# A change to a kernel

A Trainium2 kernel in raw Bass. Each change is traced through the code before it is run; then its result is given, and at the end why.

## The inputs

From the reference program:

~~~python
kernel_name = 'mk_rec_standalone_d1_rec_r8_4cb43b'
~~~

The reference program's inputs, by name, type and shape:

~~~text
r_inputs: float32 [2048, 51, 128]
L0_rec_gru_W: float32 [128, 384]
L0_rec_gru_U: float32 [128, 384]
L0_rec_gru_b: float32 [2, 384]
L0_rec_att_W1: float32 [512, 128]
L0_rec_att_b1: float32 [128]
L0_rec_att_W2: float32 [128, 64]
L0_rec_att_b2: float32 [64]
L0_rec_att_W3: float32 [64, 1]
L0_rec_att_b3: float32 [1]
L0_rec_au_Wu: float32 [128, 128]
L0_rec_au_bu: float32 [128]
L0_rec_au_Uu: float32 [128, 128]
L0_rec_au_Wr: float32 [128, 128]
L0_rec_au_br: float32 [128]
L0_rec_au_Ur: float32 [128, 128]
L0_rec_au_Wc: float32 [128, 128]
L0_rec_au_bc: float32 [128]
L0_rec_au_Uc: float32 [128, 128]
L0_rec_bn_gamma: float32 [256]
L0_rec_bn_beta: float32 [256]
L0_rec_bn_mean: float32 [256]
L0_rec_bn_var: float32 [256]
L0_rec_d_W1: float32 [256, 256]
L0_rec_d_b1: float32 [256]
L0_rec_d_W2: float32 [256, 128]
L0_rec_d_b2: float32 [128]
L0_rec_f_W: float32 [128, 1]
L0_rec_f_b: float32 [1]
~~~

## The kernel

This version passes the check below. Parts that the changes do not touch are left out, as marked.

~~~python
from contextlib import ExitStack
import concourse.bass as bass
from concourse import mybir
ALU = mybir.AluOpType
ACT = mybir.ActivationFunctionType
F32 = mybir.dt.float32
F16 = mybir.dt.float16
I32 = mybir.dt.int32
P = 128
H = P // 2
CH = 512
NC = 4
LEAKY = 0.0003
BN_EPS = 0.001
RSQRT_MAGIC = float(0x5F3759DF)
NEWTON = 4
B_XH, B_A1, B_HH, B_R, B_A2, B_GHH, B_Z, B_GXH = range(8)
B_SCORE, B_GR, B_GU = B_R, B_R, B_Z
B_PAIR = (B_XH, B_A2)
B_R0, B_Z0, B_XH0 = (B_R, B_A2), (B_Z, B_GHH), (B_XH, B_HH)
B_NEWS = (B_GXH, B_A1, B_XH, B_A2)
B_HC = B_GHH
B_D1 = ((B_HH, B_A1), (B_R, B_A2), (B_Z, B_GHH), (B_HH, B_A1))
B_D2, B_F = (B_XH, B_GXH), (B_R, B_A2)
W_Z, W_R, W_H, U_Z, U_R, U_H, A_HS, A_HN, A_2, GW_U, GW_R, GW_C, GU_U, GU_R, GU_C = range(15)
NW = 15
def columns(widths):
    at, out = 0, {}
    for name, n in widths:
        out[name] = slice(at, at + n)
        at += n
    return out, at
PACK_GRU, N_GRU = columns([("W", 3 * P), ("b", 6)])
PACK_STATE, N_STATE = columns([("U", 3 * P)])
PACK_ATT, N_ATT = columns([("W1b", P), ("W1c", P), ("W1a_W1d", 2 * P), ("W2", H), ("w3_row", H), ("w3", 1),
                           ("b1", 1), ("b2", 1), ("b3", 1)])
PACK_REST, N_REST = columns([("gated", 6 * P), ("b_gated", 3), ("gamma", 2), ("beta", 2), ("mean", 2), ("var", 2),
                             ("D1", 4 * P), ("D2", 2 * P), ("F", 1), ("b_d1", 2), ("b_d2", 1), ("b_f", 1)])
def rec_kernel(nc, xs, pack_gru, pack_state, pack_att, pack_rest, out):
    T = xs.shape[0] - 1
    NB = xs.shape[2]
    assert NB == NC * CH and xs.shape[1] == P
    ITEMS = NC * T
    LAG = 10
    HIST = 3 * NC
    LOOP_LO = 4 * NC
    LOOP_HI = ITEMS - NC
    LAST = ITEMS + LAG + 1
    TILED = 5
    SCORED = TILED + NC
    FIRST_SCORED = SCORED - 1
    EARLY = LAG + NC
    LOW_DVE = 2
    WARM = 10
    SPLIT_X, SPLIT_G = LAG - 2, LAG + 2
    assert (LOOP_HI - LOOP_LO) % HIST == 0
    def has(item):
        return 0 <= item < ITEMS
    def pairs_of(low):
        return low % NC == TILED % NC and has(low - TILED)
    def score_of(low):
        return low in (FIRST_SCORED, LAST_SCORED) or (low % NC == SCORED % NC and NC <= low - SCORED < ITEMS - NC)
    def paired(n):
        return n - (TILED - NC)
    def scored(n):
        if isinstance(n, int) and n in (FIRST_SCORED, LAST_SCORED):
            return NC if n == FIRST_SCORED else ITEMS
        return n - (SCORED - NC)
    def att_bank(item):
        return B_GXH if isinstance(item, int) and item < 2 * NC and item % 2 == 0 else B_A1
    LAST_SCORED = ITEMS - NC + SCORED - 2
    with ExitStack() as ctx:
        def sb(name, shape, dt=F32):
            return ctx.enter_context(nc.sbuf_tensor(name, shape, dt))
        def sem(name):
            return ctx.enter_context(nc.semaphore(name))
        p_gru = sb("p_gru", [P, N_GRU])
        p_state = sb("p_state", [P, N_STATE])
        p_att = sb("p_att", [P, N_ATT])
        p_rest = sb("p_rest", [P, N_REST])
        w_hi = sb("w_hi", [P, NW, P], F16)
        w_lo = sb("w_lo", [P, NW, P], F16)
        w2_scaled = sb("w2_scaled", [P, H])
        w1_news = sb("w1_news", [P, P])
        w3_abs = sb("w3_abs", [P, H])
        w3_col = sb("w3_col", [P, 4])
        w3_pair = sb("w3_pair", [P, H], F16)
        b_att2 = sb("b_att2", [P, 1])
# ... lines 89 to 118 left out
        score_rows = nc.dram_tensor("score_rows", (NC, CH), F32, kind="Internal").ap()
# ... lines 120 to 129 left out
        ps = ctx.enter_context(nc.psum_tensor("ps", [P, 8, CH], F32))
# ... lines 131 to 140 left out
        prep = sem("prep")
        b_ready = sem("b_ready")
        gru_half, gru_split = sem("gru_half"), sem("gru_split")
        state_half, state_split = sem("state_half"), sem("state_split")
        att_half, att_split = sem("att_half"), sem("att_split")
        w2_half, w2_split = sem("w2_half"), sem("w2_split")
        gated_half, gated_split = sem("gated_half"), sem("gated_split")
        bn_ready = sem("bn_ready")
        news_pe, c_ready = sem("news_pe"), sem("c_ready")
        xhi_ready, xlo_ready = sem("xhi_ready"), sem("xlo_ready")
        r_pe, hh_pe, z_pe, xh_pe = sem("r_pe"), sem("hh_pe"), sem("z_pe"), sem("xh_pe")
        r_ready, z_ready, hc_ready = sem("r_ready"), sem("z_ready"), sem("hc_ready")
# ... lines 153 to 157 left out
        a1_pe, a1p_ready, a1hi_ready, a1lo_ready = sem("a1_pe"), sem("a1p_ready"), sem("a1hi_ready"), sem("a1lo_ready")
        a2_pe, a2p_ready = [sem(f"a2_pe{p}") for p in range(2)], [sem(f"a2p_ready{p}") for p in range(2)]
        a2hi_ready, a2lo_ready = [sem(f"a2hi_ready{p}") for p in range(2)], [sem(f"a2lo_ready{p}") for p in range(2)]
        score_pe, s_ready = sem("score_pe"), sem("s_ready")
        rows_stored, score_landed = sem("rows_stored"), sem("score_landed")
        gr_pe, ghh_pe, gxh_pe, gu_pe = sem("gr_pe"), sem("ghh_pe"), sem("gxh_pe"), sem("gu_pe")
        gr_ready, gu_ready, gc_ready = sem("gr_ready"), sem("gu_ready"), sem("gc_ready")
        gt1_ready, gt2_ready, gus_ready = sem("gt1_ready"), sem("gt2_ready"), sem("gus_ready")
        gd_ready, ge_ready, g_ready = sem("gd_ready"), sem("ge_ready"), sem("g_ready")
# ... lines 167 to 174 left out
            def load_x(step, c):
                return sp.dma_start(x32[:, c, :], xs[step, :, c * CH:(c + 1) * CH])
            def load_news(c):
                sp.dma_start(news[:, c, :], xs[T, :, c * CH:(c + 1) * CH]).then_inc(news_landed[c], 16)
# ... lines 179 to 186 left out
            def load_step(step, c):
                sp.wait_ge(xlo_ready, 4 * step + (c - 3))
                load_x(step, c).then_inc(x_landed[c], 16)
            def spread_scores(scored, used, stored):
                sp.wait_ge(s_ready, scored)
                if used is not None:
                    sp.wait_ge(gus_ready, used)
                sp.dma_start(score_rows[:, :], s_rows[0:P:P // NC, :]).then_inc(rows_stored, 16)
                sp.wait_ge(rows_stored, stored)
                sp.dma_start(score[:, :, :], score_rows.partition_broadcast(P)).then_inc(score_landed, 16)
# ... lines 197 to 225 left out
            def state_news(item, count):
                c, k = item % NC, item % 2
                if isinstance(item, int) and item < NC:
                    pool.wait_ge(news_landed[c], 16)
                pool.wait_ge(h_ready, count)
                g.tensor_tensor(hn[:, k, :], h32[:, c, :], news[:, c, :], ALU.mult).then_inc(hn_ready, 1)
            def state_news_low(item, count):
                k = item % 2
                pool.wait_ge(hnhi_ready, count)
                g.tensor_tensor(hn_lo[:, k, :], hn[:, k, :], hn_hi[:, k, :], ALU.subtract).then_inc(hnlo_ready, 1)
            def state_low(item, count):
                c = item % NC
                pool.wait_ge(hhi_ready, count)
                g.tensor_tensor(h_lo[:, item % HIST, :], h32[:, c, :], h_hi[:, item % HIST, :], ALU.subtract).then_inc(hlo_ready, 1)
            def input_low(item, count):
                c = item % NC
                pool.wait_ge(xhi_ready, count)
                g.tensor_tensor(x_lo[:, c, :], x32[:, c, :], x_hi[:, c, :], ALU.subtract).then_inc(xlo_ready, 1)
            def split_state():
                hi = w_hi[:, U_Z:U_Z + 3, :].rearrange("p k m -> p (k m)")
                lo = w_lo[:, U_Z:U_Z + 3, :].rearrange("p k m -> p (k m)")
                pool.wait_ge(state_landed, 16)
                g.tensor_copy(hi, p_state[:, :]).then_inc(state_half, 1)
                pool.wait_ge(state_half, 1)
                g.tensor_tensor(lo, p_state[:, :], hi, ALU.subtract).then_inc(state_split, 1)
            def early(low):
                if low + 2 >= NC + 2:
                    if low == NC:
                        pool.wait_ge(xlo_ready, NC + 2)
                    input_low(low + 2, low + 3)
                if has(low - LAG - 1):
                    gated_share(low - LAG - 1, low - LAG, NC)
                if has(low - 1):
                    state_news(low - 1, low)
                    state_low(low - 1, low)
                    state_news_low(low - 1, low)
            def gated_share(item, count, step_count):
                pool.wait_ge(gu_ready, count)
                pool.wait_ge(score_landed, 4 * step_count)
                g.tensor_tensor(gus[:, item % 2, :], gu[:, item % 2, :], score[:, item % NC, :], ALU.mult).then_inc(gus_ready, 1)
# ... lines 266 to 271 left out
                def at(lag):
                    return s0 + (off - lag + 1)
                def landed(lag):
                    return 4 * (s0 + (off - lag - (low - lag) % NC)) + 16
# ... lines 276 to 305 left out
        def _(act):
# ... lines 307 to 310 left out
            def reset_first(c):
                act.wait_ge(r_pe, c + 1)
                a.activation(r[:, c % 2, :], ps[:, B_R0[c % 2], :], ACT.Sigmoid, bias=b_zr[:, 1:2]).then_inc(r_ready, 1)
            def candidate_first(c):
                act.wait_ge(t2_ready, c + 1)
                a.activation(hc[:, c % 2, :], t[:, c % 2, :], ACT.Tanh, bias=b_h).then_inc(hc_ready, 1)
            def update_first(c):
                act.wait_ge(z_pe, c + 1)
                a.activation(ps[:, B_Z0[c % 2], :], ps[:, B_Z0[c % 2], :], ACT.Sigmoid, bias=b_keep[:, 0:1],
                             scale=-1.0).then_inc(z_ready, 1)
            def state_high(item, count):
                act.wait_ge(h_ready, count)
                a.activation(h_hi[:, item % HIST, :], h32[:, item % NC, :], ACT.Copy).then_inc(hhi_ready, 1)
            def state_news_high(item, count):
                act.wait_ge(hn_ready, count)
                a.activation(hn_hi[:, item % 2, :], hn[:, item % 2, :], ACT.Copy).then_inc(hnhi_ready, 1)
            def relu_1_high(item, count):
                act.wait_ge(a1p_ready, count)
                a.activation(a1_hi[:, item % NC, :], ps[:, att_bank(item), :], ACT.Relu).then_inc(a1hi_ready, 1)
            def news_part(c):
                act.wait_ge(news_pe, c + 1)
                a.activation(c_news[:, c, :], ps[:, B_NEWS[c], :], ACT.Identity,
                             bias=p_att[:, PACK_ATT["b1"]]).then_inc(c_ready, 1)
            def input_high(item, landed, freed):
                c = item % NC
                act.wait_ge(x_landed[c], landed)
                if freed is not None:
                    act.wait_ge(z_pe, freed)
                a.activation(x_hi[:, c, :], x32[:, c, :], ACT.Copy).then_inc(xhi_ready, 1)
            def first_high(c):
                input_high(c, 16, None)
            def second_high(c):
                input_high(NC + c, 32, c + 1)
            def split_gated_high(k):
                act.wait_ge(rest_landed, 16)
                hi = w_hi[:, GW_U + 3 * k:GW_U + 3 * k + 3, :].rearrange("p k m -> p (k m)")
                a.activation(hi, p_rest[:, PACK_REST["gated"]][:, 3 * k * P:(3 * k + 3) * P], ACT.Copy).then_inc(gated_half, 1)
            first_high(0)
            first_high(1)
# ... lines 350 to 358 left out
            candidate_first(1)
            state_high(0, 1)
            update_first(2)
            reset_first(3)
            candidate_first(2)
            second_high(0)
            state_news_high(0, 1)
            state_high(1, 2)
            update_first(3)
            candidate_first(3)
            act.wait_ge(att_landed, 16)
            news_part(0)
            state_high(2, 3)
            state_news_high(1, 2)
            news_part(1)
            second_high(1)
            relu_1_high(0, 1)
            news_part(2)
            act.wait_ge(a1_pe, 1)
            state_news_high(2, 3)
            second_high(2)
            def relu_2(p, count):
                act.wait_ge(a2_pe[p], count)
                a.activation(ps[:, B_PAIR[p], :], ps[:, B_PAIR[p], :], ACT.Relu, bias=b_att2[:, 0:1]).then_inc(a2p_ready[p], NC)
            def high_2(p, count):
                act.wait_ge(a2p_ready[p], count)
                a.activation(a2_hi[:, p, :], ps[:, B_PAIR[p], :], ACT.Copy).then_inc(a2hi_ready[p], NC)
            def score_rows_of(count, stored):
                act.wait_ge(score_pe, count)
                if stored is not None:
                    act.wait_ge(rows_stored, stored)
                a.activation(s_rows[:, :], ps[:, B_SCORE, :], ACT.Sigmoid,
                             bias=p_att[:, PACK_ATT["b3"]]).then_inc(s_ready, NC)
            def early(low):
                if score_of(low - 1):
                    score_rows_of(scored(low - 1), None)
                if pairs_of(low - 1):
                    relu_2(0, paired(low - 1))
                    high_2(0, paired(low - 1))
                if has(low - LAG - 1):
                    act.wait_ge(gxh_pe, low - LAG)
                    a.activation(ps[:, B_GXH, :], ps[:, B_GXH, :], ACT.Tanh, bias=b_gated[:, 2:3]).then_inc(gc_ready, 1)
                act.wait_ge(r_pe, low + 1)
                a.activation(r[:, low % 2, :], ps[:, B_R, :], ACT.Sigmoid, bias=b_zr[:, 1:2]).then_inc(r_ready, 1)
                state_high(low - 1, low)
                if pairs_of(low - 1):
                    relu_2(1, paired(low - 1))
                    high_2(1, paired(low - 1))
                if has(low - LAG):
                    act.wait_ge(gu_pe, low - LAG + 1)
                    a.activation(gu[:, (low - LAG) % 2, :], ps[:, B_GU, :], ACT.Sigmoid, bias=b_gated[:, 0:1]).then_inc(gu_ready, 1)
                if low == NC:
                    news_part(3)
                    act.wait_ge(a1_pe, 2)
                    state_news_high(3, 4)
                    relu_1_high(1, 2)
                else:
                    state_news_high(low - 1, low)
                    relu_1_high(low - 2, low - 1)
                act.wait_ge(t2_ready, low + 1)
                a.activation(ps[:, B_HC, :], t[:, low % 2, :], ACT.Tanh, bias=b_h).then_inc(hc_ready, 1)
                act.wait_ge(z_pe, low + 1)
                a.activation(ps[:, B_Z, :], ps[:, B_Z, :], ACT.Sigmoid, bias=b_zr[:, 0:1]).then_inc(z_ready, 1)
                if low == NC:
                    relu_1_high(2, 3)
                if has(low - LAG - 3):
                    act.wait_ge(g_ready, low - LAG - 2)
                    a.activation(g_hi[:, (low - LAG - 3) % NC, :], g32[:, (low - LAG - 3) % NC, :], ACT.Copy).then_inc(ghi_ready, 1)
                input_high(low + 3, 16 * ((low + 3) // NC + 1), low)
                if low == SPLIT_X:
                    split_gated_high(0)
                if low == SPLIT_G:
                    split_gated_high(1)
            def slot(s0, off):
                low = off + (s0 if isinstance(s0, int) else LOOP_LO)
                def at(lag):
                    return s0 + (off - lag + 1)
                def late(lag):
                    return s0 + (off - lag + 1 - NC)
# ... lines 438 to 442 left out
                if has(low - LAG - 1):
                    if low - LAG - 1 < NC:
                        act.wait_ge(gxh_pe, at(LAG + 1))
                        a.activation(ps[:, B_GXH, :], ps[:, B_GXH, :], ACT.Tanh, bias=b_gated[:, 2:3]).then_inc(gc_ready, 1)
                    else:
                        act.wait_ge(gt2_ready, late(LAG + 1))
# ... lines 449 to 491 left out
            def head_1(c):
                for k in range(2):
                    act.wait_ge(d1_pe, 2 * c + k + 1)
                    a.activation(y1p[:, c % 2, k, :], ps[:, B_D1[c][k], :], ACT.Identity,
                                 bias=b_d1[:, k:k + 1]).then_inc(y1p_ready, 1)
            def head_2(c):
                act.wait_ge(d2_pe, c + 1)
                a.activation(y2p[:, c % 2, :], ps[:, B_D2[c % 2], :], ACT.Identity, bias=b_d2).then_inc(y2p_ready, 1)
            def head_out(c):
                act.wait_ge(f_pe, c + 1)
                a.activation(y[0:1, c, :], ps[0:1, B_F[c % 2], :], ACT.Sigmoid, bias=b_f).then_inc(y_ready, 1)
            for c in range(NC + 3):
                if c < NC:
# ... lines 505 to 510 left out
        def _(dve):
            v = nc.vector
            def split(lo, src, half, ready):
                n = src.shape[1] // P
                hi_part = w_hi[:, lo:lo + n, :].rearrange("p k m -> p (k m)")
                lo_part = w_lo[:, lo:lo + n, :].rearrange("p k m -> p (k m)")
                v.tensor_copy(hi_part, src).then_inc(half, 1)
                dve.wait_ge(half, 1)
                v.tensor_tensor(lo_part, src, hi_part, ALU.subtract).then_inc(ready, 1)
            def split_gated_low(k):
                hi = w_hi[:, GW_U + 3 * k:GW_U + 3 * k + 3, :].rearrange("p k m -> p (k m)")
                lo = w_lo[:, GW_U + 3 * k:GW_U + 3 * k + 3, :].rearrange("p k m -> p (k m)")
                dve.wait_ge(gated_half, k + 1)
                v.tensor_tensor(lo, p_rest[:, PACK_REST["gated"]][:, 3 * k * P:(3 * k + 3) * P], hi, ALU.subtract).then_inc(gated_split, 1)
            w1_state = p_att[:, PACK_ATT["W1a_W1d"]]
            def prepare_att_1():
                w1a, w1b, w1c = w1_state[:, 0:P], p_att[:, PACK_ATT["W1b"]], p_att[:, PACK_ATT["W1c"]]
                dve.wait_ge(att_landed, 16)
                v.tensor_tensor(w1_news[:, :], w1b, w1c, ALU.add).then_inc(prep, 1)
                v.tensor_tensor(w1a, w1a, w1b, ALU.subtract).then_inc(prep, 1)
            def split_att_1_high():
                dve.wait_ge(prep, 2)
                v.tensor_copy(w_hi[:, A_HS:A_HS + 2, :].rearrange("p k m -> p (k m)"), w1_state).then_inc(att_half, 1)
            def split_att_1_low():
                hi, lo = (w[:, A_HS:A_HS + 2, :].rearrange("p k m -> p (k m)") for w in (w_hi, w_lo))
                dve.wait_ge(att_half, 1)
                v.tensor_tensor(lo, w1_state, hi, ALU.subtract).then_inc(att_split, 1)
            def prepare_att_2():
                w3, w3_row = p_att[:, PACK_ATT["w3"]], p_att[:, PACK_ATT["w3_row"]]
                v.scalar_tensor_tensor(out=w3_abs[:, :], in0=w3_row, scalar=-1.0, in1=w3_row,
                                       op0=ALU.mult, op1=ALU.max).then_inc(prep, 1)
                v.tensor_scalar(w3_col[:, 0:1], w3, 0.0, None, ALU.is_gt).then_inc(prep, 1)
                v.tensor_scalar(w3_col[:, 1:2], w3, 0.0, None, ALU.is_lt).then_inc(prep, 1)
                v.scalar_tensor_tensor(out=w3_col[:, 3:4], in0=w3, scalar=-1.0, in1=w3,
                                       op0=ALU.mult, op1=ALU.max).then_inc(prep, 1)
                v.memset(w3_pair[:, :], 0.0).then_inc(prep, 1)
                dve.wait_ge(prep, 7)
                v.tensor_tensor(w2_scaled[:, :], p_att[:, PACK_ATT["W2"]], w3_abs[:, :], ALU.mult).then_inc(prep, 1)
                v.tensor_tensor(w3_col[:, 2:3], w3_col[:, 0:1], w3_col[:, 1:2], ALU.subtract).then_inc(prep, 1)
                v.tensor_tensor(b_att2[:, :], p_att[:, PACK_ATT["b2"]], w3_col[:, 3:4], ALU.mult).then_inc(prep, 1)
                dve.wait_ge(prep, 10)
                v.tensor_scalar(w3_pair[0:H, 0:H // 2], ones[0:H, 0:H // 2], w3_col[0:H, 2:3], None, ALU.mult).then_inc(prep, 1)
                v.tensor_scalar(w3_pair[H:P, H // 2:H], ones[H:P, 0:H // 2], w3_col[H:P, 2:3], None, ALU.mult).then_inc(prep, 1)
                v.tensor_copy(w_hi[:, A_2, 0:H], w2_scaled[:, :]).then_inc(w2_half, 1)
                dve.wait_ge(w2_half, 1)
                v.tensor_tensor(w_lo[:, A_2, 0:H], w2_scaled[:, :], w_hi[:, A_2, 0:H], ALU.subtract).then_inc(w2_split, 1)
            def low_2(p, count):
                dve.wait_ge(a2hi_ready[p], count)
                v.tensor_tensor(a2_lo[:, p, :], ps[:, B_PAIR[p], :], a2_hi[:, p, :], ALU.subtract).then_inc(a2lo_ready[p], NC)
            def attention_1_news(item, count):
                dve.wait_ge(a1_pe, count)
                v.tensor_tensor(ps[:, att_bank(item), :], c_news[:, item % NC, :], ps[:, att_bank(item), :], ALU.add).then_inc(a1p_ready, 1)
            def attention_1_low(item, count):
                k = item % NC
                dve.wait_ge(a1hi_ready, count)
                v.scalar_tensor_tensor(out=a1_lo[:, k, :], in0=ps[:, att_bank(item), :], scalar=0.0,
                                       in1=a1_hi[:, k, :], op0=ALU.max, op1=ALU.subtract).then_inc(a1lo_ready, 1)
            def gated_difference(item, count):
                dve.wait_ge(gc_ready, count)
                v.tensor_tensor(ps[:, B_GXH, :], ps[:, B_GXH, :], g32[:, item % NC, :], ALU.subtract).then_inc(gd_ready, 1)
            def gated_step(item, count):
                dve.wait_ge(gd_ready, count)
                dve.wait_ge(gus_ready, count)
                v.tensor_tensor(ps[:, B_GXH, :], ps[:, B_GXH, :], gus[:, item % 2, :], ALU.mult).then_inc(ge_ready, 1)
            def gated_state(item, count):
                dve.wait_ge(ge_ready, count)
                v.tensor_tensor(g32[:, item % NC, :], g32[:, item % NC, :], ps[:, B_GXH, :], ALU.add).then_inc(g_ready, 1)
            var, scale, shift, u, root = bn_t[:, 0, :], bn_t[:, 4, :], bn_t[:, 5, :], bn_t[:, 1, :], bn_t[:, 2, :]
            def bn_guess():
                v.tensor_scalar(var, p_rest[:, PACK_REST["var"]], BN_EPS, None, ALU.add).then_inc(bn_ready, 1)
                dve.wait_ge(bn_ready, 1)
                v.tensor_scalar(u.bitcast(I32), var.bitcast(I32), 1, None, ALU.logical_shift_right).then_inc(bn_ready, 1)
                dve.wait_ge(bn_ready, 2)
                v.tensor_scalar(root.bitcast(I32), u.bitcast(I32), -1, RSQRT_MAGIC, ALU.mult, ALU.add).then_inc(bn_ready, 1)
            def bn_newton(i):
                dve.wait_ge(bn_ready, 4 * i + 3)
                v.tensor_tensor(u, root, root, ALU.mult).then_inc(bn_ready, 1)
                dve.wait_ge(bn_ready, 4 * i + 4)
                v.tensor_tensor(u, u, var, ALU.mult).then_inc(bn_ready, 1)
                dve.wait_ge(bn_ready, 4 * i + 5)
                v.tensor_scalar(u, u, -0.5, 1.5, ALU.mult, ALU.add).then_inc(bn_ready, 1)
                dve.wait_ge(bn_ready, 4 * i + 6)
                v.tensor_tensor(root, root, u, ALU.mult).then_inc(bn_ready, 1)
            def bn_fold():
                dve.wait_ge(bn_ready, 4 * NEWTON + 3)
                v.tensor_tensor(scale, root, p_rest[:, PACK_REST["gamma"]], ALU.mult).then_inc(bn_ready, 1)
                dve.wait_ge(bn_ready, 4 * NEWTON + 4)
                v.tensor_tensor(u, p_rest[:, PACK_REST["mean"]], scale, ALU.mult).then_inc(bn_ready, 1)
                dve.wait_ge(bn_ready, 4 * NEWTON + 5)
                v.tensor_tensor(shift, p_rest[:, PACK_REST["beta"]], u, ALU.subtract).then_inc(bn_ready, 1)
            def bn_news():
                dve.wait_ge(bn_ready, 4 * NEWTON + 6)
                v.tensor_scalar(news_bn[:, :, :], news[:, :, :], scale[:, 1:2], shift[:, 1:2],
                                ALU.mult, ALU.add).then_inc(bn_ready, 1)
            def early(low):
                k = low % 2
                if pairs_of(low - 1):
                    low_2(0, paired(low - 1))
                dve.wait_ge(hh_pe, low - NC + 1)
                dve.wait_ge(r_ready, low + 1)
                v.scalar_tensor_tensor(out=t[:, k, :], in0=ps[:, B_HH, :], scalar=b_hs,
                                       in1=r[:, k, :], op0=ALU.add, op1=ALU.mult).then_inc(t1_ready, NC + 1 if low == NC else 1)
                if has(low - LAG - 1):
                    gated_difference(low - LAG - 1, low - LAG)
                dve.wait_ge(c_ready, min(low - 1, NC))
                item = low - 2 if low > NC else 1
                attention_1_news(item, item + 1)
                if pairs_of(low - 1):
                    low_2(1, paired(low - 1))
                dve.wait_ge(t1_ready, low + 1)
                dve.wait_ge(xh_pe, low + 1)
                v.tensor_tensor(t[:, k, :], t[:, k, :], ps[:, B_XH, :], ALU.add).then_inc(t2_ready, 1)
                if has(low - LAG - 1):
                    gated_step(low - LAG - 1, low - LAG)
                attention_1_low(item, item + 1)
                if has(low - LAG - 1):
                    gated_state(low - LAG - 1, low - LAG)
                dve.wait_ge(hc_ready, low + 1)
                v.tensor_tensor(d[:, k, :], h32[:, low % NC, :], ps[:, B_HC, :], ALU.subtract).then_inc(d_early, 1)
                dve.wait_ge(d_early, low - NC + 1)
                dve.wait_ge(z_ready, low + 1)
                v.tensor_tensor(d[:, k, :], d[:, k, :], ps[:, B_Z, :], ALU.mult).then_inc(e_ready, NC + 1 if low == NC else 1)
                dve.wait_ge(e_ready, low + 1)
                v.tensor_tensor(h32[:, low % NC, :], d[:, k, :], ps[:, B_HC, :], ALU.add).then_inc(h_ready, 1)
                if low == NC:
                    dve.wait_ge(c_ready, 3)
                    attention_1_news(2, 3)
                    attention_1_low(2, 3)
                if low == SPLIT_X:
                    split_gated_low(0)
                if low == SPLIT_G:
                    split_gated_low(1)
            def slot(s0, off):
                low = off + (s0 if isinstance(s0, int) else LOOP_LO)
                def at(lag):
                    return s0 + (off - lag + 1)
                def late(lag):
                    return s0 + (off - lag + 1 - NC)
# ... lines 649 to 695 left out
            def input_low(item):
                c = item % NC
                dve.wait_ge(xhi_ready, item + 1)
                dve.wait_ge(xlo_ready, item)
                v.tensor_tensor(x_lo[:, c, :], x32[:, c, :], x_hi[:, c, :], ALU.subtract).then_inc(xlo_ready, 1)
            for c in range(LOW_DVE):
                input_low(c)
            dve.wait_ge(zeroed, 2)
            def candidate_first(c):
                dve.wait_ge(r_ready, c + 1)
                dve.wait_ge(xh_pe, c + 1)
                v.scalar_tensor_tensor(out=t[:, c % 2, :], in0=r[:, c % 2, :], scalar=b_hs, in1=ps[:, B_XH0[c % 2], :],
                                       op0=ALU.mult, op1=ALU.add).then_inc(t2_ready, 1)
            def new_state_first(c):
                dve.wait_ge(hc_ready, c + 1)
                dve.wait_ge(z_ready, c + 1)
                v.tensor_tensor(h32[:, c, :], hc[:, c % 2, :], ps[:, B_Z0[c % 2], :], ALU.mult).then_inc(h_ready, 1)
            candidate_first(0)
            candidate_first(1)
            new_state_first(0)
            prepare_att_1()
            candidate_first(2)
            new_state_first(1)
            split_att_1_high()
            candidate_first(3)
            new_state_first(2)
            split_att_1_low()
            new_state_first(3)
            input_low(NC)
            input_low(NC + 1)
            dve.wait_ge(c_ready, 1)
            attention_1_news(0, 1)
            attention_1_low(0, 1)
            prepare_att_2()
            for s in range(NC, EARLY):
                early(s)
            for s in range(EARLY, LOOP_LO):
# ... lines 733 to 757 left out
            def head_1(c):
                for k in range(2):
                    dve.wait_ge(y1p_ready, 2 * c + k + 1)
                    if c >= 2:
                        dve.wait_ge(d2_pe, c - 1)
                    v.scalar_tensor_tensor(out=y1[:, c % 2, k, :], in0=y1p[:, c % 2, k, :], scalar=LEAKY,
                                           in1=y1p[:, c % 2, k, :], op0=ALU.mult, op1=ALU.max).then_inc(y1_ready, 1)
            def head_2(c):
                dve.wait_ge(y2p_ready, c + 1)
                v.scalar_tensor_tensor(out=y2[:, c % 2, :], in0=y2p[:, c % 2, :], scalar=LEAKY,
                                       in1=y2p[:, c % 2, :], op0=ALU.mult, op1=ALU.max).then_inc(y2_ready, 1)
# ... lines 769 to 774 left out
        def _(pe):
            m = nc.tensor
            def split_product(bank, w, hi, lo, start, stop):
                m.matmul(ps[:, bank, :], w_hi[:, w, :], hi, start=start, stop=False)
                m.matmul(ps[:, bank, :], w_hi[:, w, :], lo, start=False, stop=False)
                return m.matmul(ps[:, bank, :], w_lo[:, w, :], hi, start=False, stop=stop)
            def news_part(c):
                pe.wait_ge(news_landed[c], 16)
                if c == 0:
                    pe.wait_ge(prep, 1)
                if c >= 2:
                    pe.wait_ge(t2_ready, 3)
                    pe.wait_ge(r_ready, 4)
                m.matmul(ps[:, B_NEWS[c], :], w1_news[:, :], news[:, c, :], start=True, stop=True).then_inc(news_pe, 1)
            def attention_1(item, count):
                c, k, bank = item % HIST, item % 2, att_bank(item)
                pe.wait_ge(hlo_ready, count)
                split_product(bank, A_HS, h_hi[:, c, :], h_lo[:, c, :], start=True, stop=False)
                pe.wait_ge(hnlo_ready, count)
                split_product(bank, A_HN, hn_hi[:, k, :], hn_lo[:, k, :], start=False, stop=True).then_inc(a1_pe, 1)
            def candidate_state(item, count):
                pe.wait_ge(hlo_ready, count)
                return split_product(B_HH, U_H, h_hi[:, item % HIST, :], h_lo[:, item % HIST, :], start=True, stop=True).then_inc(hh_pe, 1)
# ... lines 798 to 827 left out
            candidate_state(0, 1)
            def scores(count):
                for p in range(2):
                    pe.wait_ge(a2lo_ready[p], count)
                for part in (a2_hi, a2_lo):
                    for p in range(2):
                        done = m.matmul(ps[p * H:(p + 1) * H, B_SCORE, :], w3_pair[:, :], part[:, p, :],
                                        start=part is a2_hi, stop=part is a2_lo)
                done.then_inc(score_pe, NC)
            def attention_2(p):
                done = None
                for w, a1 in ((w_hi, a1_hi), (w_lo, a1_hi), (w_hi, a1_lo)):
                    for k in range(2):
                        done = m.matmul(ps[k * H:(k + 1) * H, B_PAIR[p], :], w[:, A_2, 0:H], a1[:, 2 * p + k, :],
                                        start=w is w_hi and a1 is a1_hi, stop=a1 is a1_lo)
                done.then_inc(a2_pe[p], NC)
            def early(low):
                x = (x_hi[:, low % NC, :], x_lo[:, low % NC, :])
                h = (h_hi[:, (low - NC) % HIST, :], h_lo[:, (low - NC) % HIST, :])
                hg = (h_hi[:, (low - LAG) % HIST, :], h_lo[:, (low - LAG) % HIST, :])
                pe.wait_ge(r_ready, low)
                if score_of(low - 1):
                    pe.wait_ge(s_ready, scored(low - 1))
                pe.wait_ge(xlo_ready, low + 1)
                split_product(B_R, W_R, *x, start=True, stop=False)
                pe.wait_ge(hlo_ready, low - NC + 1)
                split_product(B_R, U_R, *h, start=False, stop=True).then_inc(r_pe, 1)
                if low == NC:
                    pe.wait_ge(c_ready, 2)
                    attention_1(1, 2)
                else:
                    item = low - 2
                    pe.wait_ge(a1lo_ready, item - 1 if item < 2 * NC else item)
                    attention_1(item, item + 1)
                if has(low - LAG):
                    if low == LAG:
                        pe.wait_ge(gated_split, 1)
                    pe.wait_ge(e_ready, low)
                    split_product(B_GU, GW_U, *hg, start=True, stop=True).then_inc(gu_pe, 1)
                if low == NC:
                    pe.wait_ge(c_ready, 3)
                if pairs_of(low - 1):
                    pe.wait_ge(a2lo_ready[0], paired(low - 1))
                pe.wait_ge(t2_ready, low)
                split_product(B_XH, W_H, *x, start=True, stop=True).then_inc(xh_pe, 1)
                if has(low - LAG):
                    if low == LAG:
                        pe.wait_ge(a1lo_ready, 2 * NC - 1)
                    else:
                        pe.wait_ge(g_ready, low - LAG)
                    split_product(B_GXH, GW_C, *hg, start=True, stop=True).then_inc(gxh_pe, 1)
                    pe.wait_ge(gu_ready, low - LAG + 1)
                elif low == NC:
                    pe.wait_ge(h_ready, NC)
                else:
                    pe.wait_ge(e_ready, low)
                split_product(B_Z, W_Z, *x, start=True, stop=False)
                split_product(B_Z, U_Z, *h, start=False, stop=True).then_inc(z_pe, 1)
                if low == NC:
                    pe.wait_ge(a1lo_ready, 1)
                    attention_1(2, 3)
                pe.wait_ge(t1_ready, low + 1)
                candidate_state(low - NC + 1, low - NC + 2)
                if score_of(low):
                    scores(scored(low))
                if pairs_of(low):
                    pe.wait_ge(a1lo_ready, low - 1)
                    pe.wait_ge(t2_ready, low + 1)
                    attention_2(0)
                    if low == TILED:
                        pe.wait_ge(c_ready, NC)
                        pe.wait_ge(w2_split, 1)
                    else:
                        pe.wait_ge(a2lo_ready[1], paired(low - NC))
                    attention_2(1)
            def slot(s0, off):
                low = off + (s0 if isinstance(s0, int) else LOOP_LO)
                def at(lag):
                    return s0 + (off - lag + 1)
                def late(lag):
                    return s0 + (off - lag + 1 - NC)
                def parts(hi, lo, n, lag):
                    k = (low - lag) % n
                    return hi[:, k, :], lo[:, k, :]
# ... lines 912 to 915 left out
                if has(low - 2):
                    pe.wait_ge(a1lo_ready, at(3))
                    attention_1(low - 2, at(2))
                if gru:
# ... lines 920 to 1008 left out
            def head_1_state(c):
                pe.wait_ge(gbn_ready, c + 1)
                for k in range(2):
                    m.matmul(ps[:, B_D1[c][k], :], dw1[:, 0, k * P:(k + 1) * P], g_bn[:, c, :],
                             start=False, stop=True).then_inc(d1_pe, 1)
            def head_2(c):
                if c == 0:
                    pe.wait_ge(a2lo_ready[0], ITEMS)
                elif c == 1:
                    pe.wait_ge(g_ready, ITEMS)
                else:
                    pe.wait_ge(y2p_ready, c - 1)
                bank = B_D2[c % 2]
                pe.wait_ge(y1_ready, 2 * c + 2)
                m.matmul(ps[:, bank, :], dw2[:, 0, :], y1[:, c % 2, 0, :], start=True, stop=False)
                m.matmul(ps[:, bank, :], dw2[:, 1, :], y1[:, c % 2, 1, :], start=False, stop=True).then_inc(d2_pe, 1)
            def head_out(c):
                if c < 2:
                    pe.wait_ge(y1p_ready, 4)
                else:
                    pe.wait_ge(y_ready, c - 1)
                pe.wait_ge(y2_ready, c + 1)
                m.matmul(ps[0:1, B_F[c % 2], :], p_rest[:, PACK_REST["F"]], y2[:, c % 2, :],
                         start=True, stop=True).then_inc(f_pe, 1)
# ... lines 1033 to 1044 left out
def kernel(**inputs):
# ... lines 1046 to 1050 left out
    def column(v):
        return v.reshape(-1, P).T
    def row(v):
        return np.broadcast_to(v.reshape(1, -1), (P, v.size))
    def twice(v):
        return np.concatenate([v.reshape(H, 1)] * 2)
    def pack(parts, n):
        out = np.ascontiguousarray(np.concatenate(parts, axis=1))
        assert out.shape == (P, n)
        return out
    w1 = w["att_W1"]
    arrays = {
        "xs": np.ascontiguousarray(x.transpose(1, 2, 0)),
        "pack_gru": pack([w["gru_W"], column(w["gru_b"])], N_GRU),
        "pack_state": pack([w["gru_U"]], N_STATE),
        "pack_att": pack([w1[P:2 * P], w1[2 * P:3 * P], w1[0:P], w1[3 * P:4 * P], w["att_W2"], row(w["att_W3"]),
                          twice(w["att_W3"]), column(w["att_b1"]), twice(w["att_b2"]), row(w["att_b3"])], N_ATT),
        "pack_rest": pack([w["au_Wu"], w["au_Wr"], w["au_Wc"], w["au_Uu"], w["au_Ur"], w["au_Uc"],
                           column(w["au_bu"]), column(w["au_br"]), column(w["au_bc"]),
# ... lines 1070 to 1075 left out
    for name, value in arrays.items():
        feed[f"in_{name}"] = value
        args.append(nc.dram_tensor(f"in_{name}", value.shape, mybir.dt.from_np(value.dtype), kind="ExternalInput").ap())
    out = nc.dram_tensor("out_y", (1, x.shape[0]), F32, kind="ExternalOutput").ap()
# ... lines 1080 to 1083 left out
~~~

## The check

Each version is built for the chip and then run in the instruction-level simulator with its race detector on. The run must end, and the outputs must be finite and agree with the reference within bounds. A version can fail by a data race, a semaphore race, a deadlock, NaN or inf, wrong values, a read of memory that it has not written, or a refusal by the build. The simulator fills memory that was never written with NaN and refuses most reads of bytes that still belong to an earlier tile. The race detector takes semaphore waits and drains, with what follows from them, as order. Queue order serves between TensorE's matmuls and transposes, except in the row-tile case below; on another engine it does not order a compute instruction's write after an earlier compute instruction's read, whatever the distance. It also counts as data races, when nothing orders them, two engines on one PSUM bank and 32-partition quadrant, reads included; two matmuls from different row tiles of one tiling mode into one bank and quadrant; and two Pool instructions in which different Q7 cores both read or both write the same 16 partitions, the cores being counted from each operand's start partition. A wait on an engine's compute instruction covers its earlier compute instructions. Most reads of SBUF or PSUM bytes last written under another tensor's name are refused, padding included.

## Change 1, to the kernel above

~~~diff
--- before.py
+++ after.py
@@ -32,7 +32,7 @@
     return out, at
 PACK_GRU, N_GRU = columns([("W", 3 * P), ("b", 6)])
 PACK_STATE, N_STATE = columns([("U", 3 * P)])
-PACK_ATT, N_ATT = columns([("W1b", P), ("W1c", P), ("W1a_W1d", 2 * P), ("W2", H), ("w3_row", H), ("w3", 1),
+PACK_ATT, N_ATT = columns([("W1b", P), ("W1c", P), ("W1a_W1d_W2", 2 * P + H), ("w3", 1),
                            ("b1", 1), ("b2", 1), ("b3", 1)])
 PACK_REST, N_REST = columns([("gated", 6 * P), ("b_gated", 3), ("gamma", 2), ("beta", 2), ("mean", 2), ("var", 2),
                              ("D1", 4 * P), ("D2", 2 * P), ("F", 1), ("b_d1", 2), ("b_d2", 1), ("b_f", 1)])
@@ -52,7 +52,7 @@
     EARLY = LAG + NC
     LOW_DVE = 2
     WARM = 10
-    SPLIT_X, SPLIT_G = LAG - 2, LAG + 2
+    SPLIT_X, SPLIT_G = LAG - 3, LAG + 1
     assert (LOOP_HI - LOOP_LO) % HIST == 0
     def has(item):
         return 0 <= item < ITEMS
@@ -80,9 +80,7 @@
         p_rest = sb("p_rest", [P, N_REST])
         w_hi = sb("w_hi", [P, NW, P], F16)
         w_lo = sb("w_lo", [P, NW, P], F16)
-        w2_scaled = sb("w2_scaled", [P, H])
         w1_news = sb("w1_news", [P, P])
-        w3_abs = sb("w3_abs", [P, H])
         w3_col = sb("w3_col", [P, 4])
         w3_pair = sb("w3_pair", [P, H], F16)
         b_att2 = sb("b_att2", [P, 1])
@@ -143,7 +141,6 @@
         gru_half, gru_split = sem("gru_half"), sem("gru_split")
         state_half, state_split = sem("state_half"), sem("state_split")
         att_half, att_split = sem("att_half"), sem("att_split")
-        w2_half, w2_split = sem("w2_half"), sem("w2_split")
         gated_half, gated_split = sem("gated_half"), sem("gated_split")
         bn_ready = sem("bn_ready")
         news_pe, c_ready = sem("news_pe"), sem("c_ready")
@@ -359,27 +356,28 @@
             candidate_first(1)
             state_high(0, 1)
             update_first(2)
+            state_news_high(0, 1)
             reset_first(3)
             candidate_first(2)
-            second_high(0)
-            state_news_high(0, 1)
             state_high(1, 2)
             update_first(3)
+            second_high(0)
             candidate_first(3)
             act.wait_ge(att_landed, 16)
-            news_part(0)
             state_high(2, 3)
             state_news_high(1, 2)
+            news_part(0)
             news_part(1)
             second_high(1)
+            news_part(2)
             relu_1_high(0, 1)
-            news_part(2)
             act.wait_ge(a1_pe, 1)
             state_news_high(2, 3)
             second_high(2)
             def relu_2(p, count):
                 act.wait_ge(a2_pe[p], count)
-                a.activation(ps[:, B_PAIR[p], :], ps[:, B_PAIR[p], :], ACT.Relu, bias=b_att2[:, 0:1]).then_inc(a2p_ready[p], NC)
+                a.activation(ps[:, B_PAIR[p], :], ps[:, B_PAIR[p], :], ACT.Relu, bias=b_att2[:, 0:1],
+                             scale=w3_col[:, 3:4]).then_inc(a2p_ready[p], NC)
             def high_2(p, count):
                 act.wait_ge(a2p_ready[p], count)
                 a.activation(a2_hi[:, p, :], ps[:, B_PAIR[p], :], ACT.Copy).then_inc(a2hi_ready[p], NC)
@@ -390,9 +388,9 @@
                 a.activation(s_rows[:, :], ps[:, B_SCORE, :], ACT.Sigmoid,
                              bias=p_att[:, PACK_ATT["b3"]]).then_inc(s_ready, NC)
             def early(low):
-                if score_of(low - 1):
-                    score_rows_of(scored(low - 1), None)
                 if pairs_of(low - 1):
+                    if low - 1 == TILED:
+                        act.wait_ge(prep, 8)
                     relu_2(0, paired(low - 1))
                     high_2(0, paired(low - 1))
                 if has(low - LAG - 1):
@@ -409,17 +407,19 @@
                     a.activation(gu[:, (low - LAG) % 2, :], ps[:, B_GU, :], ACT.Sigmoid, bias=b_gated[:, 0:1]).then_inc(gu_ready, 1)
                 if low == NC:
                     news_part(3)
-                    act.wait_ge(a1_pe, 2)
-                    state_news_high(3, 4)
                     relu_1_high(1, 2)
                 else:
                     state_news_high(low - 1, low)
+                    if low == FIRST_SCORED:
+                        score_rows_of(NC, None)
                     relu_1_high(low - 2, low - 1)
                 act.wait_ge(t2_ready, low + 1)
                 a.activation(ps[:, B_HC, :], t[:, low % 2, :], ACT.Tanh, bias=b_h).then_inc(hc_ready, 1)
                 act.wait_ge(z_pe, low + 1)
                 a.activation(ps[:, B_Z, :], ps[:, B_Z, :], ACT.Sigmoid, bias=b_zr[:, 0:1]).then_inc(z_ready, 1)
                 if low == NC:
+                    act.wait_ge(a1_pe, 2)
+                    state_news_high(3, 4)
                     relu_1_high(2, 3)
                 if has(low - LAG - 3):
                     act.wait_ge(g_ready, low - LAG - 2)
@@ -522,38 +522,34 @@
                 lo = w_lo[:, GW_U + 3 * k:GW_U + 3 * k + 3, :].rearrange("p k m -> p (k m)")
                 dve.wait_ge(gated_half, k + 1)
                 v.tensor_tensor(lo, p_rest[:, PACK_REST["gated"]][:, 3 * k * P:(3 * k + 3) * P], hi, ALU.subtract).then_inc(gated_split, 1)
-            w1_state = p_att[:, PACK_ATT["W1a_W1d"]]
+            att_cols = 2 * P + H
+            att_w = p_att[:, PACK_ATT["W1a_W1d_W2"]]
+            att_hi = w_hi[:, A_HS:A_HS + 3, :].rearrange("p k m -> p (k m)")[:, 0:att_cols]
+            att_lo = w_lo[:, A_HS:A_HS + 3, :].rearrange("p k m -> p (k m)")[:, 0:att_cols]
             def prepare_att_1():
-                w1a, w1b, w1c = w1_state[:, 0:P], p_att[:, PACK_ATT["W1b"]], p_att[:, PACK_ATT["W1c"]]
+                w1a, w1b, w1c = att_w[:, 0:P], p_att[:, PACK_ATT["W1b"]], p_att[:, PACK_ATT["W1c"]]
                 dve.wait_ge(att_landed, 16)
                 v.tensor_tensor(w1_news[:, :], w1b, w1c, ALU.add).then_inc(prep, 1)
                 v.tensor_tensor(w1a, w1a, w1b, ALU.subtract).then_inc(prep, 1)
-            def split_att_1_high():
+            def split_att_high():
                 dve.wait_ge(prep, 2)
-                v.tensor_copy(w_hi[:, A_HS:A_HS + 2, :].rearrange("p k m -> p (k m)"), w1_state).then_inc(att_half, 1)
-            def split_att_1_low():
-                hi, lo = (w[:, A_HS:A_HS + 2, :].rearrange("p k m -> p (k m)") for w in (w_hi, w_lo))
+                v.tensor_copy(att_hi, att_w).then_inc(att_half, 1)
+            def split_att_low():
                 dve.wait_ge(att_half, 1)
-                v.tensor_tensor(lo, w1_state, hi, ALU.subtract).then_inc(att_split, 1)
+                v.tensor_tensor(att_lo, att_w, att_hi, ALU.subtract).then_inc(att_split, 1)
             def prepare_att_2():
-                w3, w3_row = p_att[:, PACK_ATT["w3"]], p_att[:, PACK_ATT["w3_row"]]
-                v.scalar_tensor_tensor(out=w3_abs[:, :], in0=w3_row, scalar=-1.0, in1=w3_row,
-                                       op0=ALU.mult, op1=ALU.max).then_inc(prep, 1)
+                w3 = p_att[:, PACK_ATT["w3"]]
                 v.tensor_scalar(w3_col[:, 0:1], w3, 0.0, None, ALU.is_gt).then_inc(prep, 1)
                 v.tensor_scalar(w3_col[:, 1:2], w3, 0.0, None, ALU.is_lt).then_inc(prep, 1)
                 v.scalar_tensor_tensor(out=w3_col[:, 3:4], in0=w3, scalar=-1.0, in1=w3,
                                        op0=ALU.mult, op1=ALU.max).then_inc(prep, 1)
                 v.memset(w3_pair[:, :], 0.0).then_inc(prep, 1)
-                dve.wait_ge(prep, 7)
-                v.tensor_tensor(w2_scaled[:, :], p_att[:, PACK_ATT["W2"]], w3_abs[:, :], ALU.mult).then_inc(prep, 1)
+                dve.wait_ge(prep, 6)
                 v.tensor_tensor(w3_col[:, 2:3], w3_col[:, 0:1], w3_col[:, 1:2], ALU.subtract).then_inc(prep, 1)
                 v.tensor_tensor(b_att2[:, :], p_att[:, PACK_ATT["b2"]], w3_col[:, 3:4], ALU.mult).then_inc(prep, 1)
-                dve.wait_ge(prep, 10)
+                dve.wait_ge(prep, 8)
                 v.tensor_scalar(w3_pair[0:H, 0:H // 2], ones[0:H, 0:H // 2], w3_col[0:H, 2:3], None, ALU.mult).then_inc(prep, 1)
                 v.tensor_scalar(w3_pair[H:P, H // 2:H], ones[H:P, 0:H // 2], w3_col[H:P, 2:3], None, ALU.mult).then_inc(prep, 1)
-                v.tensor_copy(w_hi[:, A_2, 0:H], w2_scaled[:, :]).then_inc(w2_half, 1)
-                dve.wait_ge(w2_half, 1)
-                v.tensor_tensor(w_lo[:, A_2, 0:H], w2_scaled[:, :], w_hi[:, A_2, 0:H], ALU.subtract).then_inc(w2_split, 1)
             def low_2(p, count):
                 dve.wait_ge(a2hi_ready[p], count)
                 v.tensor_tensor(a2_lo[:, p, :], ps[:, B_PAIR[p], :], a2_hi[:, p, :], ALU.subtract).then_inc(a2lo_ready[p], NC)
@@ -612,6 +608,8 @@
                                        in1=r[:, k, :], op0=ALU.add, op1=ALU.mult).then_inc(t1_ready, NC + 1 if low == NC else 1)
                 if has(low - LAG - 1):
                     gated_difference(low - LAG - 1, low - LAG)
+                    gated_step(low - LAG - 1, low - LAG)
+                    gated_state(low - LAG - 1, low - LAG)
                 dve.wait_ge(c_ready, min(low - 1, NC))
                 item = low - 2 if low > NC else 1
                 attention_1_news(item, item + 1)
@@ -620,11 +618,7 @@
                 dve.wait_ge(t1_ready, low + 1)
                 dve.wait_ge(xh_pe, low + 1)
                 v.tensor_tensor(t[:, k, :], t[:, k, :], ps[:, B_XH, :], ALU.add).then_inc(t2_ready, 1)
-                if has(low - LAG - 1):
-                    gated_step(low - LAG - 1, low - LAG)
                 attention_1_low(item, item + 1)
-                if has(low - LAG - 1):
-                    gated_state(low - LAG - 1, low - LAG)
                 dve.wait_ge(hc_ready, low + 1)
                 v.tensor_tensor(d[:, k, :], h32[:, low % NC, :], ps[:, B_HC, :], ALU.subtract).then_inc(d_early, 1)
                 dve.wait_ge(d_early, low - NC + 1)
@@ -716,17 +710,17 @@
             prepare_att_1()
             candidate_first(2)
             new_state_first(1)
-            split_att_1_high()
+            split_att_high()
             candidate_first(3)
             new_state_first(2)
-            split_att_1_low()
+            split_att_low()
             new_state_first(3)
             input_low(NC)
+            prepare_att_2()
             input_low(NC + 1)
             dve.wait_ge(c_ready, 1)
             attention_1_news(0, 1)
             attention_1_low(0, 1)
-            prepare_att_2()
             for s in range(NC, EARLY):
                 early(s)
             for s in range(EARLY, LOOP_LO):
@@ -846,8 +840,8 @@
                 h = (h_hi[:, (low - NC) % HIST, :], h_lo[:, (low - NC) % HIST, :])
                 hg = (h_hi[:, (low - LAG) % HIST, :], h_lo[:, (low - LAG) % HIST, :])
                 pe.wait_ge(r_ready, low)
-                if score_of(low - 1):
-                    pe.wait_ge(s_ready, scored(low - 1))
+                if low == FIRST_SCORED + 1:
+                    pe.wait_ge(s_ready, NC)
                 pe.wait_ge(xlo_ready, low + 1)
                 split_product(B_R, W_R, *x, start=True, stop=False)
                 pe.wait_ge(hlo_ready, low - NC + 1)
@@ -859,6 +853,9 @@
                     item = low - 2
                     pe.wait_ge(a1lo_ready, item - 1 if item < 2 * NC else item)
                     attention_1(item, item + 1)
+                if low == FIRST_SCORED:
+                    pe.wait_ge(r_ready, low + 1)
+                    scores(NC)
                 if has(low - LAG):
                     if low == LAG:
                         pe.wait_ge(gated_split, 1)
@@ -871,11 +868,6 @@
                 pe.wait_ge(t2_ready, low)
                 split_product(B_XH, W_H, *x, start=True, stop=True).then_inc(xh_pe, 1)
                 if has(low - LAG):
-                    if low == LAG:
-                        pe.wait_ge(a1lo_ready, 2 * NC - 1)
-                    else:
-                        pe.wait_ge(g_ready, low - LAG)
-                    split_product(B_GXH, GW_C, *hg, start=True, stop=True).then_inc(gxh_pe, 1)
                     pe.wait_ge(gu_ready, low - LAG + 1)
                 elif low == NC:
                     pe.wait_ge(h_ready, NC)
@@ -888,15 +880,18 @@
                     attention_1(2, 3)
                 pe.wait_ge(t1_ready, low + 1)
                 candidate_state(low - NC + 1, low - NC + 2)
-                if score_of(low):
-                    scores(scored(low))
+                if has(low - LAG):
+                    if low == LAG:
+                        pe.wait_ge(a1lo_ready, 2 * NC - 1)
+                    else:
+                        pe.wait_ge(g_ready, low - LAG)
+                    split_product(B_GXH, GW_C, *hg, start=True, stop=True).then_inc(gxh_pe, 1)
                 if pairs_of(low):
                     pe.wait_ge(a1lo_ready, low - 1)
                     pe.wait_ge(t2_ready, low + 1)
                     attention_2(0)
                     if low == TILED:
                         pe.wait_ge(c_ready, NC)
-                        pe.wait_ge(w2_split, 1)
                     else:
                         pe.wait_ge(a2lo_ready[1], paired(low - NC))
                     attention_2(1)
@@ -1063,7 +1058,7 @@
         "xs": np.ascontiguousarray(x.transpose(1, 2, 0)),
         "pack_gru": pack([w["gru_W"], column(w["gru_b"])], N_GRU),
         "pack_state": pack([w["gru_U"]], N_STATE),
-        "pack_att": pack([w1[P:2 * P], w1[2 * P:3 * P], w1[0:P], w1[3 * P:4 * P], w["att_W2"], row(w["att_W3"]),
+        "pack_att": pack([w1[P:2 * P], w1[2 * P:3 * P], w1[0:P], w1[3 * P:4 * P], w["att_W2"],
                           twice(w["att_W3"]), column(w["att_b1"]), twice(w["att_b2"]), row(w["att_b3"])], N_ATT),
         "pack_rest": pack([w["au_Wu"], w["au_Wr"], w["au_Wc"], w["au_Uu"], w["au_Ur"], w["au_Uc"],
                            column(w["au_bu"]), column(w["au_br"]), column(w["au_bc"]),
~~~

### Trace

1. The diff, in order.
 - PACK_ATT: W1a, W1d and W2 become one field; w3_row goes.
 - SPLIT_X and SPLIT_G: 8 and 12 become 7 and 11.
 - Buffers w2_scaled and w3_abs, and semaphores w2_half and w2_split, go.
 - ACT prologue: state_news_high(0,1), second_high(0), news_part(0) and relu_1_high(0,1) move.
 - relu_2: gains `scale=w3_col[:, 3:4]`, with a wait on prep 8.
 - ACT early: score_rows moves to `low == FIRST_SCORED`; state_news_high(3,4) moves later.
 - DVE: one split over A_HS..A_2; prepare_att_2 is shorter and earlier; gated_step and gated_state follow gated_difference.
 - PE early: the s_ready wait is narrowed; scores(NC) is placed at FIRST_SCORED; GXH goes after candidate_state; `if score_of(low): scores(scored(low))` and the w2_split wait go.
 - kernel: pack_att loses row(w3).

2. Pack. The fields sum to 128+128+320+4 = 580 columns. The array gives 4*128+64+1+1+1+1 = 580, in the order W1b, W1c, W1a, W1d, W2, w3, b1, b2, b3. Slices and data agree.

3. Split. A_HS, A_HN and A_2 are 6, 7 and 8, so columns 0:320 of the flattened slots put W2 into `w_hi[:, A_2, 0:H]`. The copy waits on prep 2, after W1a-W1b. Does PE reach A_2 without w2_split? attention_2 waits `a1lo_ready`, a DVE increment issued after split_att_low, and such a wait covers DVE's earlier instructions. That closes it.

4. Scaling. prep counts: 2 after prepare_att_1, then 3 (is_gt), 4 (is_lt), 5 (abs), 6 (memset), 7 (sign), 8 (b_att2), 9 and 10 (w3_pair). The waits on 6 and 8 match, and ACT's prep 8 covers both w3_col[:,3] and b_att2. The Trainium skill's ScalarE page says ACTIVATE computes func(scale*in+bias), with per-partition pointers allowed, so relu(|w3|x+|w3|b2) equals the old scaled W2. w3_pair has no direct wait, but scores waits a2lo_ready, from a later DVE instruction.

5. ACT prologue. state_news_high(0,1) needs h_ready 1, already needed by the preceding state_high(0,1). second_high(0) needs z_pe 1 and x_landed 32, whose load needs xlo_ready 1. state_high(2,3) needs h_ready 3, hence hc_ready 3 and z_ready 3, both issued earlier on ACT. news_part(2) needs t2_ready 3 and r_ready 4, also available. DVE's input_low(5) needs xhi_ready 6, from second_high(1), which depends on no later DVE work. The Pool and PE prologue orders are partly left out; no cycle shows in the printed lines.

6. ACT early(4). relu_1_high(1,2) waits a1p_ready 2, which DVE gives after c_ready 3; news_part(3) precedes it and waits on nothing from it. state_news_high(3,4) overwrites hn_hi[1], read by attention_1(1); `act.wait_ge(a1_pe, 2)` still stands before it. PE's attention_1(2,3) needs hnlo_ready 3, not 4, so delaying item 3 blocks nothing there.

7. Gated chain. At low=10 PE issues GXH after candidate_state, behind a1lo_ready 7, which covers item 6, the last even item in the GXH bank. At low=11 ACT applies tanh on gxh_pe 1. DVE runs difference, step (gus_ready 1) and state. gus needs score_landed 16, whose source is the first scores, s_ready 4, at low=8. PE's next GXH waits g_ready 1, which DVE now gives earlier. B_Z still follows gu_ready, and the e_ready wait remains before GU. The moves are sound.

8. First scores. FIRST_SCORED = 5+4-1 = 8. PE early(8) waits r_ready 9 and a2lo_ready 4 (low_2 ran at low=6), writes B_R and sets score_pe 4. ACT early(8) reads it after state_news_high(7,8), which needs only h_ready 8 from early(7). PE early(9) waits s_ready 4 before reusing B_R. No loop of waits.

9. Which scores did the removed general block issue? In `score_of`, SCORED = 9. low=8 is true as FIRST_SCORED. low=9 has 9%4 = 1 but 9-9 = 0 < NC, so it is false. low=10, 11 and 12 have the wrong remainder. low=13 has 13%4 = 1 and 13-9 = 4, which satisfies `NC <= low - SCORED`; the upper limit holds too, since the divisibility assertion and loop bounds give ITEMS well above 8. EARLY = 10+4 = 14, and DVE prints `for s in range(NC, EARLY): early(s)`, so trips are 4 to 13. So low=13 is an early trip, and the old PE early issued `scores(scored(13))` = scores(8), for items 4 to 7.

10. Does another changed line issue scores(8)? The only scores call left in early is under `low == FIRST_SCORED`, with count NC = 4. The hunk that removed `if score_of(low)` put only GXH in its place. PE's slot and its driver loop are partly left out, but the diff does not touch them. If slot also issued scores(8), the old kernel would have computed that group twice and run score_pe one group ahead; its exact counts argue against that.

11. Consequence. After early(13) score_pe stands at 4. The old ACT early had its read at `score_of(low - 1)`, which for low-1=13 means low=14, outside early; so the wait for score_pe >= 8 belongs to ACT's unchanged slot code. The next PE trip with score_of true is low=17, three slots on. ACT is a strict FIFO queue per the Trainium skill's PSUM page, so behind that wait no r_ready, z_ready or hc_ready of later items is issued. PE needs r_ready before each new B_R, so it cannot reach slot 17 to raise score_pe. Even past that, s_ready 8 and the second score spread would be missing for gated_share of items 4 to 7.

12. Could the lost group instead give wrong values? Only if ACT did not wait on score_pe, but score_rows_of opens with `act.wait_ge(score_pe, count)`. Ordinary waits cannot pass short of their count.

13. Weighing. Packing, scaling, the split, the ACT moves and the gated reorder all close. The narrowed condition on PE's early drops scores(8) at low=13, and that is schedule-independent. The residual doubt is the unseen PE driver loop, if it leaves early before 13. The forecast is a hang soon after slot 14, with ACT waiting for score_pe 8 and PE waiting for ACT.

Verdict before the run: it deadlocks (chance of passing: 10 in 100).

### Result

The version deadlocked.

~~~text
DeadlockException: Deadlock detected!
simulate(): machine quiescent with 7 timeline(s) still parked — deadlock:
  Core 0: ACT waits for PE, PE waits for ACT.
  The program has branches, so an instruction said to be still to come may never run.
  Core 0: ACT is stuck at I-953 (EventSemaphore, just before kernel.py:388): score_pe (Sem159) is 4 and must be >= 8. PE I-3512 (Matmult, kernel.py:828) would add 4, but comes 185 instructions after I-3267, where PE is stuck; 5 more instructions would add to it.
  Core 0: PE is stuck at I-3267 (EventSemaphore, just before kernel.py:772): s_ready (Sem160) is 4 and must be >= 8. ACT I-954 (Activation, kernel.py:388) would add 4, but comes 1 instruction after I-953, where ACT is stuck; 6 more instructions would add to it.
  Core 0: PL is stuck at I-297 (TensorTensor, kernel.py:232): hnhi_ready (Sem145) is 13 and must be >= 14. ACT I-972 (Activation, kernel.py:323) would add 1, but comes 14 instructions after I-953, where ACT is stuck; 18 more instructions would add to it.
  Core 0: DVE is stuck at I-1915 (EventSemaphore, just before kernel.py:555): a2hi_ready0 (Sem155) is 8 and must be >= 12. ACT I-958 (Activation, kernel.py:383) would add 4, but comes 5 instructions after I-953, where ACT is stuck; 5 more instructions would add to it.
  Core 0: SP is stuck at I-4772 (FusedRegOps, just before kernel.py:191): s_ready (Sem160) is 4 and must be >= 8. ACT I-954 (Activation, kernel.py:388) would add 4, but comes 1 instruction after I-953, where ACT is stuck; 6 more instructions would add to it.
~~~

## Trying a fix

Steps 9 to 11 found this fault: PE's early lost `scores(scored(13))`, so score_pe (Sem159) stays at 4 where ACT needs 8, and s_ready (Sem160) stays at 4 for PE and SP. The group must return to trip 13, behind t1_ready 14.

~~~diff
--- before.py
+++ after.py
@@ -881,4 +881,6 @@
                 pe.wait_ge(t1_ready, low + 1)
                 candidate_state(low - NC + 1, low - NC + 2)
+                if low != FIRST_SCORED and score_of(low):
+                    scores(scored(low))
                 if has(low - LAG):
                     if low == LAG:
~~~

The condition is true only at trip 13 and issues scores(8), so score_pe reaches 8. The wait for t1_ready 14 implies r_ready 14, so bank B_R is already read, and a2lo_ready 8 of both pairs comes from trip 10. Trip 8 keeps its moved group and is not counted twice. The risk is a race in the moved gated work or the left-out slots that the deadlock hid; no printed line shows one. Chance of passing: 88 in 100.

The patched version passed the check.

The run confirms that the lost group was the fault and that the moved work holds with it, though no hunk was tested alone; the patched version was not run on a chip. The patch cures the fault; its only waits, for `a2lo_ready` 8 inside `scores`, are those of the call that the change removed. It gives up only the removal of this call: trip 8 keeps its moved group. By the printed lines the group could also stand after the GXH product, before `if pairs_of(low):`.

## Why change 1 failed

The rule is the code's own: a semaphore wait for a count passes only if increments that do not depend on the wait itself add up to that count. Before the change one condition, `score_of`, chose the trips of `early` on which PE issued a group of scores, and the printed waits of ACT and PE in `early` used the same condition for the trip before. The next group on PE would add 4 as well, but the message places it behind the wait for `s_ready` 8, which needs ACT's read. A chip would hang too (not run); the Trainium skill's page on hangs lists unsatisfiable semaphore waits as a cause.

The trace in hindsight. The cause was the right one. Step 9 decided it by finding that low = 13 still belongs to `early`.

Step 8: "needs only h_ready 8" is false; `state_news_high` waits `hn_ready` 8, which Pool raises after `h_ready` 8 and after its `input_low` wait on `xhi_ready` 11. Step 5 names `h_ready` 1 for `state_news_high(0, 1)` in the same way, where the wait is on `hn_ready` 1. No deadlock follows at either place.

Step 11 blocks PE through "PE needs r_ready before each new B_R"; the message shows PE stopped at `s_ready` 8.

Steps 10 and 11 rested on left-out `slot` and driver lines. The result settles both: ACT's read of that group does wait for `score_pe` 8, and no unseen PE line issues it beforehand. Step 13's doubt about the driver loop is settled by the patched version's pass.

To carry over. When a condition over loop trips is narrowed, evaluate the old and the new condition on every trip of that loop, and follow each lost increment to the waits that count on it, in that loop or after it.
